# A change to a kernel

A Trainium2 kernel in raw Bass. Each change is traced through the code before it is run; then its result is given, and at the end why.

## The inputs

From the reference program:

~~~python
kernel_name = 'mk_xattn_ffn_d2_seqx_r8_412e62'
~~~

The reference program's inputs, by name, type and shape:

~~~text
x: float32 [8, 128, 256]
ctx_2048: float32 [8, 128, 256]
L0_xattn_encoding: float32 [2, 1, 1, 256, 8]
L0_xattn_Wq: float32 [128, 128]
L0_xattn_bq: float32 [128]
L0_xattn_Wk: float32 [128, 128]
L0_xattn_bk: float32 [128]
L0_xattn_Wv: float32 [128, 128]
L0_xattn_bv: float32 [128]
L0_xattn_Wm: float32 [128, 128]
L0_xattn_bm: float32 [128]
L0_ffn_router_weight: float32 [16, 256]
L0_ffn_e_bias: float32 [16]
L0_ffn_w_up: float32 [16, 256, 128]
L0_ffn_w_down: float32 [16, 128, 256]
L0_ffn_shared_up: float32 [256, 512]
L0_ffn_shared_down: float32 [512, 256]
L1_xattn_Wq: float32 [256, 256]
L1_xattn_Wk: float32 [256, 256]
L1_xattn_Wv: float32 [256, 256]
L1_ffn_W: float32 [256, 256]
L1_ffn_bias: float32 [256]
L1_ffn_rw1: float32 [64, 256]
L1_ffn_rb1: float32 [64]
L1_ffn_rw2: float32 [32, 64]
L1_ffn_rb2: float32 [32]
L1_ffn_A: float32 [16, 16, 256]
L1_ffn_B: float32 [16, 256, 16]
L1_ffn_gates: float32 [16]
~~~

## The kernel

This version passes the check below. Parts that the changes do not touch are left out, as marked.

~~~python
# ... lines 1 to 3 stand in the diff
import concourse.bass as bass
from concourse import mybir
F32 = mybir.dt.float32
BF16 = mybir.dt.bfloat16
I32 = mybir.dt.int32
ALU = mybir.AluOpType
ACT = mybir.ActivationFunctionType
AX_X = mybir.AxisListType.X
P = 128
NB = 8
D = 256
# ... lines 15 to 19 left out
ROWS = 64
# ... lines 21 to 23 left out
SETS = 3
PAIRS = 8
# ... lines 26 to 37 left out
TILES = SORTED + NE - 1
ROW_PAIRS = SORTED // 2
TILE_PAIRS = (TILES + 1) // 2
# ... lines 41 to 45 left out
        self.eng, self.sem, self.base, self.n = eng, sem, 0, 0
    def then(self, ins):
        self.n += 1
        ins.then_inc(self.sem, 1)
        self.eng.wait_ge(self.sem, self.base + self.n)
    def enter(self, i, per):
        self.start, self.per, self.base, self.n = self.base + self.n, per, self.base + self.n + i * per, 0
    def leave(self, times):
        assert self.n == self.per, self.n
        self.base, self.n = self.start + times * self.per, 0
def build(nc, t, out):
    with ExitStack() as ctx:
        def sb(name, shape, dt=F32):
            return ctx.enter_context(nc.sbuf_tensor(name, shape, dt))
        def sem(name):
            return ctx.enter_context(nc.semaphore(name))
        psum = ctx.enter_context(nc.psum_tensor("psum", [P, 8, 512], F32))
# ... lines 63 to 67 left out
        eye16 = sb("eye16", [P, P], BF16)
# ... lines 69 to 79 left out
        parts = [sb(f"parts{i}", [P, 2, 3, D], BF16) for i in range(2)]
        qstk = [sb(f"qstk{i}", [P, PAIRS, D], BF16) for i in range(SETS)]
        kstk = [sb(f"kstk{i}", [P, PAIRS, D], BF16) for i in range(SETS)]
# ... lines 83 to 97 left out
        rows = sb("rows", [P, 4 * NE + D])
# ... lines 99 to 106 left out
        gsum = sb("gsum", [P, NB, 4])
        hot_all = sb("hot_all", [P, 2, NB, NE])
        hot = [hot_all[:, i] for i in range(2)]
# ... lines 110 to 115 stand in the diff
        count_s = sb("count_s", [P, NE])
        begin = sb("begin", [P, NE + 1])
        begin_i = sb("begin_i", [1, 2, NE], I32)
# ... lines 119 to 163 left out
        misc_full = sem("misc_full")
        misc_free = sem("misc_free")
# ... lines 166 to 174 left out
        hi_done = sem("hi_done")
        rest_done = sem("rest_done")
        mid_done = sem("mid_done")
        lo_done = sem("lo_done")
        parts_out = [sem(f"parts_out{i}") for i in range(SETS)]
        stack_in = [[sem(f"stack_in{i}{h}") for h in range(2)] for i in range(SETS)]
        parts_c = [sem(f"parts_c{i}") for i in range(2)]
        keys_c = [[sem(f"keys_c{i}{h}") for h in range(2)] for i in range(SETS)]
        queries_c = [[sem(f"queries_c{i}{h}") for h in range(2)] for i in range(SETS)]
# ... lines 184 to 194 left out
        relu_done = sem("relu_done")
        a_done = sem("a_done")
        y_full = sem("y_full")
        y_free = sem("y_free")
# ... lines 199 to 211 left out
        const_ready = sem("const_ready")
# ... lines 213 to 226 left out
        t_full = sem("t_full")
        t_done = sem("t_done")
        u_full = sem("u_full")
# ... lines 230 to 235 stand in the diff
        gathered = [sem(f"gathered{i}") for i in range(NB)]
        xt_full = sem("xt_full")
        xt_free = sem("xt_free")
# ... lines 239 to 248 left out
        def misc(u):
            return psum[:, 4 + (u % 3 if u < A_END else u % 2), :]
        def exp_buf(k):
            return psum[:, 2 * (k % 2):2 * (k % 2) + 2, :]
        def pv_bank(i):
            return psum[:, 6 + i, :]
        def ffn_x(b):
            return (qstk if b < NB // 2 else kstk)[2][:].rearrange("p k n -> p (k n)").bitcast(F32)[
# ... lines 257 to 310 left out
        def count(uses, steps, flags, b):
            return sum(len(uses(spot, *flags(b))) for spot in range(2 * steps))
# ... lines 313 to 326 left out
        def first_use(start, uses, steps, flags, b):
            if isinstance(b, int):
                return start + sum(count(uses, steps, flags, x) for x in range(b))
            per = count(uses, steps, flags, 1)
            return start + count(uses, steps, flags, 0) - per + per * b
        CHUNK = NCH // 4
        FFN_IN = 16 * (2 * 4 + 2)
        B_EARLY = 6
# ... lines 335 to 341 stand in the diff
                   (6, 6): ("dh", 0), (7, 3): ("dlg", 0)}
        def c_uses(spot, o, m, t, pqk, late):
            u = [("v",)] if m and spot == 0 else []
            u += [("qT",)] if t and spot == 3 else []
            u += [("o",)] if o and spot == 4 else []
            u += [("xT",)] if pqk and spot == 5 else []
# ... lines 348 to 352 left out
        def c_index(flags, use):
            return [x for spot in range(2 * C_STEPS) for x in c_uses(spot, *flags)].index(use)
        C_FIRST = B_END + len(C_PRO)
        def c_base(b):
            return first_use(C_FIRST, c_uses, C_STEPS, c_flags, b)
        C_END = c_base(NB)
        D_USES = [("o",), ("dxT", 4), ("dxT", 5), ("dxT", 6), ("dxT", 7), ("dh", 1), ("dlg", 1)]
        def d_index(use):
            return C_END + D_USES.index(use)
        def xt_bank(b):
            return psum[:, 4 + b % 2, :]
        wm_bank, lg_bank, rank_bank = psum[:, 6, 0:D], psum[:, 7, 0:NB * NE], psum[:, 6, 0:P + NE]
        def y_banks(c):
            return psum[:, 2:4, :] if c == 0 else psum[:, 7:8, :]
        def shared_rows(c):
            first, n = SHARED_OF[c]
            return slice(first * P, (first + n) * P)
# ... lines 370 to 373 left out
        def parts_count(b):
            return 96 * (b // SETS + 1) + 16 * (b % SETS == 0)
# ... lines 376 to 381 left out
        def take_rest(eng, par):
            eng.tensor_tensor(qk_rest[:], qk[:], parts[par][:, :, 0, :], ALU.subtract).then_inc(rest_done, 1)
        def take_third(eng, par, tens=slice(0, 2)):
            eng.tensor_tensor(parts[par][:, tens, 2, :], qk_rest[:, tens, :], parts[par][:, tens, 1, :], ALU.subtract
                              ).then_inc(lo_done, 1)
        block = ctx.enter_context(nc.Block())
        @block.sync
        def _(sp):
# ... lines 390 to 405 left out
            def write_keys(src, par, done):
                for first, n in ((0, 3), (3, 2), (5, 1)):
                    sp.dma_start(by_channel(par, 1, first, n), src[:, 0:n, :]).then_inc(done, 16)
# ... lines 409 to 411 left out
            def read_stack(par, half, done):
                sp.dma_start(qstk[par][:, 4 * half:4 * half + 4, :], stack_rows(par, 0, half)).then_inc(done, 16)
                sp.dma_start(kstk[par][:, 4 * half:4 * half + 4, :], stack_rows(par, 1, half)).then_inc(done, 16)
            def first_to_dram():
                src = parts[0]
                sp.wait_ge(hi_done, 1)
                sp.dma_start(by_channel(0, 0, 0, 3), src[:, 0, 0:1, :].broadcast_to((P, 3, D))).then_inc(parts_out[0], 16)
                sp.dma_start(by_channel(0, 1, 0, 4)[:, 0:4:3, :], src[:, 1, 0:1, :].broadcast_to((P, 2, D))
                             ).then_inc(parts_out[0], 16)
                sp.dma_start(by_channel(0, 1, 5, 1), src[:, 1, 0:1, :]).then_inc(parts_out[0], 16)
                sp.wait_ge(mid_done, 1)
                sp.dma_start(by_channel(0, 0, 3, 2), src[:, 0, 1:2, :].broadcast_to((P, 2, D))).then_inc(parts_out[0], 16)
                sp.dma_start(by_channel(0, 1, 1, 4)[:, 0:4:3, :], src[:, 1, 1:2, :].broadcast_to((P, 2, D))
                             ).then_inc(parts_out[0], 16)
                sp.wait_ge(lo_done, 1)
                sp.dma_start(by_channel(0, 0, 5, 1), src[:, 0, 2:3, :]).then_inc(parts_out[0], 16)
                sp.dma_start(by_channel(0, 1, 2, 1), src[:, 1, 2:3, :]).then_inc(parts_out[0], 16)
            def parts_to_dram(b):
                sp.wait_ge(lo_done, b + 1)
                for half in range(2):
                    if b >= SETS:
                        sp.wait_ge(stack_in[b % SETS][half], 32 * (b // SETS))
                write_parts(parts[b % 2], b % SETS, parts_out[b % SETS])
            def stack_from_dram(b, half):
                sp.wait_ge(parts_out[b % SETS], parts_count(b))
                if b >= SETS:
                    sp.wait_ge(st_full, (b - SETS) * PAIRS + 4 * half + 4)
                read_stack(b % SETS, half, stack_in[b % SETS][half])
            def max_rows(b, half, ready):
                sp.wait_ge(misc_free, ready)
# ... lines 442 to 445 left out
            sp.wait_ge(fill_out, 16 * 2 * SETS)
            first_to_dram()
            sp.wait_ge(parts_out[0], parts_count(0))
            for half in range(2):
                sp.dma_start(qstk[0][:, 4 * half:4 * half + 4, :], stack_rows(0, 0, half)).then_inc(stack_in[0][half], 16)
# ... lines 451 to 466 left out
            for dst, name in ((wr, "wr"), (rows, "rows")):
# ... lines 468 to 473 left out
            def keys_c_to_dram(b):
                src = k_parts(b // 2)[:, b % 2]
                rows_c = key_scr[b].rearrange("(c t) n -> c t n", t=8)
                for first, n in ((0, 3), (3, 2), (5, 3)):
                    sp.dma_start(rows_c[:, first:first + n, :], src[:, 0:n, :]).then_inc(k_out, 16)
            def keys_c_from_dram(b):
                if b >= SETS:
                    sp.wait_ge(st_full, NB * PAIRS + (b - SETS) * C_STEPS + 4)
                for half in range(2):
                    sp.dma_start(kstk[b % SETS][:, 4 * half:4 * half + 4, :],
                                 key_scr[b].rearrange("(k r) n -> r k n", r=P)[:, 4 * half:4 * half + 4, :]
# ... lines 485 to 499 stand in the diff
            def load_pair(n):
                if n >= IN_DEPTH:
                    sp.wait_ge(t_full, n - IN_DEPTH + 1)
                sp.dma_start(tile_x(n).rearrange("p (t d) -> p t d", d=D), pair_rows(sorted_x, n)
                             ).then_inc(tile_in[n % IN_DEPTH], 16)
            def store_pair(n):
                sp.wait_ge(y_out, n + 1)
# ... lines 507 to 513 left out
            for n in range(TILE_PAIRS):
# ... lines 515 to 517 left out
                if n in (2, 6, 10, 12):
                    p = (2, 6, 10, 12).index(n)
                    sp.wait_ge(k_lo, p + 1)
                    keys_c_to_dram(2 * p)
                    keys_c_to_dram(2 * p + 1)
            for r in range(OUT_DEPTH):
                sp.wait_ge(y_stored[r], 16 * times_of(r, TILE_PAIRS, OUT_DEPTH))
            sp.wait_ge(k_out, 16 * 3 * NB)
# ... lines 526 to 532 stand in the diff
                queries_c_from_dram(b)
            for b in range(NB):
                sp.wait_ge(result, b + 1)
                sp.dma_start(out[b], xall[:, b, :]).then_inc(out_done, 16)
            sp.wait_ge(out_done, 16 * NB)
        @block.tensor
        def _(pe):
            def project(b, w, bank):
# ... lines 541 to 544 left out
                last.then_inc(misc_full, 1)
# ... lines 546 to 550 left out
            def max_scores(par, pair, banks):
                for nb in range(2):
                    for s in range(2):
                        rows = slice(ROWS * s, ROWS * s + ROWS)
                        last = nc.tensor.matmul(banks[s][:, nb * D:(nb + 1) * D],
                                                qstk[par][rows, pair, nb * P:(nb + 1) * P], kstk[par][rows, pair, :],
                                                start=True, stop=True)
                last.then_inc(misc_full, 2)
            def max_transpose(half, bank):
                o = bank.bitcast(BF16)
                for nb in range(2):
                    last = nc.tensor.transpose(o[0:24, nb * P:(nb + 1) * P],
                                               mpart[:, half, nb, :], eye16[:])
                last.then_inc(misc_full, 1)
            def scores(b, k, first=False):
# ... lines 566 to 569 left out
                for mb in range(2):
                    for s in range(2):
                        rows = slice(ROWS * s, ROWS * s + ROWS)
# ... lines 573 to 591 left out
            def turn_x(b):
                pe.wait_ge(xn_ready, NB + b + 1)
                if b < 2:
                    pe.wait_ge(misc_free, A_END)
# ... lines 596 to 603 left out
            nc.tensor.matmul(misc(0)[:, 0:1], wa[:, 5, :], cols[:, 4:5], start=True, stop=True).then_inc(misc_full, 1)
            for use in PROLOGUE[1:]:
                kind, b = use[0:2]
                u = PRO_AT[use]
                if u + banks_of(use) > 3:
                    pe.wait_ge(misc_free, u - 3 + banks_of(use))
# ... lines 610 to 615 left out
                elif kind == "v":
                    values(0, misc(u)).then_inc(misc_full, 1)
# ... lines 618 to 626 left out
            def a_use(use, bank, u):
                kind, b = use[0:2]
                late = any(u == A_AT["v+wm", x] + 3 for x in range(NB - 1))
                pe.wait_ge(misc_free, u - 3 + banks_of(use) + late)
                if kind == "max":
                    if use[2] % 4 == 0:
                        pe.wait_ge(stack_in[b % SETS][use[2] // 4], 32 * (b // SETS + 1))
# ... lines 634 to 643 left out
                else:
# ... lines 645 to 649 left out
                    last.then_inc(misc_full, 1)
# ... lines 651 to 665 left out
            def transposes(blocks, bank):
                for n, blk in enumerate(blocks):
                    last = nc.tensor.transpose(bank[:, n * P:(n + 1) * P], blk, eye[:])
                last.then_inc(misc_full, 1)
            def up(c, g):
                n = c * N_SHARED + g
                if n >= 2:
                    pe.wait_ge(relu_done, n - 1)
                else:
                    pe.wait_ge(k_raw, n + 1)
                if c == 2:
                    pe.wait_ge(r_done, TILE_PAIRS - 1 + n % 2)
# ... lines 678 to 682 left out
            def down(c, g):
# ... lines 684 to 689 left out
                for j in range(SHARED_OF[c][1]):
                    last = nc.tensor.matmul(y_banks(c)[:, j // 2, (j % 2) * D:(j % 2 + 1) * D],
                                            act2[n % 2][:, j * P:(j + 1) * P], wdn[:, NE + g, :],
                                            start=(g == 0 and j % 2 == 0), stop=(g == N_SHARED - 1),
                                            skip_group_check=True)
# ... lines 695 to 704 left out
            def rank():
                pe.wait_ge(const_ready, 2)
# ... lines 707 to 765 left out
            for n in range(2 * N_SHARED):
                down(n // N_SHARED, n % N_SHARED)
                if n + 2 < 2 * N_SHARED:
                    up((n + 2) // N_SHARED, (n + 2) % N_SHARED)
# ... lines 770 to 772 left out
            def d_use(kind, n, bank):
# ... lines 774 to 776 left out
                elif kind == "dh":
                    for s in range(2):
                        cols_of = slice(n * HALF + s * D, n * HALF + s * D + D)
# ... lines 780 to 782 left out
                    last.then_inc(misc_full, 1)
                else:
                    for j in range(4):
# ... lines 786 to 797 stand in the diff
                elif kind == "qT":
                    transposes([qkn[:, 0, f * P:(f + 1) * P] for f in range(2)], bank)
                elif kind == "v":
                    for f in range(2):
                        last = nc.tensor.matmul(bank[:, 0:D], ctx_all[:, b, f * P:(f + 1) * P], wc[:, f, 2 * D:3 * D],
                                                start=(f == 0), stop=(f == 1))
                    last.then_inc(misc_full, 1)
                else:
                    pe.wait_ge(o3_ready, NB + b + 1)
                    transposes([o3[:, f * P:(f + 1) * P] for f in range(2)], bank)
            def scores_c(b, k):
                par = b % SETS
                pe.wait_ge(exp_done, NB * PAIRS + b * C_STEPS + k)
# ... lines 811 to 817 stand in the diff
                            at, rows = 2 * pp + ch, slice(ROWS * s, ROWS * s + ROWS)
                            last = nc.tensor.matmul(exp_buf(k)[:, s, at * P:(at + 1) * P],
                                                    kstk[par][rows, 2 * k + pp, ch * P:(ch + 1) * P],
                                                    qstk[par][rows, 2 * k + pp, ch * P:(ch + 1) * P],
# ... lines 822 to 837 left out
            def turn(n):
# ... lines 839 to 841 left out
                for t_ in range(2):
                    for f in range(2):
                        last = nc.tensor.transpose(psum[:, 6 + n % 2, (2 - 2 * t_ + f) * P:(3 - 2 * t_ + f) * P],
# ... lines 845 to 859 left out
            def tile_down(n, experts):
                pe.wait_ge(s_done, n + 1)
                if n >= 2:
                    pe.wait_ge(y_out, n - 1)
                for t_, tile in enumerate(tiles_of(n)):
                    w = wdn[:, bass.ds(experts[tile], 1), :].rearrange("p o d -> p (o d)")
                    last = nc.tensor.matmul(psum[:, 2 + n % 2, t_ * D:(t_ + 1) * D],
# ... lines 867 to 870 left out
            for n in range(-2, TILE_PAIRS):
                if n == -1:
                    pe.wait_ge(y_free, 2)
                if n + 2 < ROW_PAIRS:
                    turn(n + 2)
                if 0 <= n + 1 < TILE_PAIRS:
# ... lines 877 to 881 left out
            for n in range(2 * N_SHARED - 2, 3 * N_SHARED):
                if n >= 2 * N_SHARED:
                    down(2, n - 2 * N_SHARED)
# ... lines 885 to 900 stand in the diff
                n = 0
                for spot in range(2 * C_STEPS):
                    step = spot // 2
                    if spot % 2:
                        pv_c(b, b0 % 2, step)
                    elif step < C_STEPS - 1:
                        scores_c(b, step + 1)
                    elif m:
                        scores_c(b + 1, 0)
                    for kind, *what in c_uses(spot, *flags):
                        u = c_base(b) + n
                        if kind in ("dxT", "dh", "dlg"):
                            pe.wait_ge(misc_free, u - 1 if kind == "dxT" else u)
                            d_use(kind, what[0], misc(u))
                            n += 1
                            continue
                        pe.wait_ge(misc_free, u - 1)
                        c_use(kind, b + AHEAD[kind], (b0 + AHEAD[kind]) % 2, misc(c_base(b0) + n), u)
# ... lines 919 to 924 left out
            def ring(use):
                u = d_index(use)
                if use[0] == "o":
                    pe.wait_ge(misc_free, u - 1)
                    c_use("o", NB - 1, 1, misc(u), u)
                else:
                    pe.wait_ge(misc_free, u - 1 if use[0] == "dxT" else u)
# ... lines 932 to 954 left out
            pe.wait_ge(misc_free, C_END)
# ... lines 956 to 985 left out
        def _(act):
# ... lines 987 to 990 left out
            def first_parts(b):
                act.wait_ge(qk_ready, b + 2)
                if b >= 2:
                    act.wait_ge(parts_out[(b - 2) % SETS], parts_count(b - 2))
                nc.scalar.copy(parts[b % 2][:, :, 0, :], qk[:]).then_inc(hi_done, 1)
            def second_parts(b):
                act.wait_ge(rest_done, b + 1)
                nc.scalar.copy(parts[b % 2][:, :, 1, :], qk_rest[:]).then_inc(mid_done, 1)
            def take_values(b):
                u = A_AT["v+wm", b - 1]
                act.wait_ge(misc_full, u + 1)
# ... lines 1002 to 1009 left out
            act.dma_start(eye16[:], t["eye16"]).then_inc(eye_in, 16)
            act.dma_start(ctx_all[:, 2, :], t["ctx"][2]).then_inc(ctx_in[2], 16)
            act.drain().then_inc(exp_done, 1)
# ... lines 1013 to 1018 left out
            act.wait_ge(parts_out[0], parts_count(0))
# ... lines 1020 to 1037 left out
            def activate(c, g):
# ... lines 1039 to 1041 left out
                nc.scalar.activation(rel[n % 2][:, 0:width], psum[:, n % 2, 0:width], ACT.Relu).then_inc(relu_done, 1)
                act.wait_ge(relu_done, n + 1)
# ... lines 1044 to 1052 left out
            def square_keys(p):
                act.wait_ge(k_full, p + 1)
                nc.scalar.activation(k_squares(p), psum[:, p, :], ACT.Square).then_inc(k_squared, 1)
                nc.scalar.copy(k_flat(p), psum[:, p, :]).then_inc(k_raw, 1)
# ... lines 1057 to 1062 left out
            def keys_mid(p):
                act.wait_ge(k_rest, p + 1)
                nc.scalar.copy(k_parts(p)[:, :, 1, :], qk_rest[:]).then_inc(k_mid, 1)
            def take_weights(n):
                if n >= 2:
                    act.wait_ge(u_full, n - 1)
                for t_, tile in enumerate(tiles_of(n)):
                    w = wup[:, :, bass.ds(experts[tile], 1), :].rearrange("p f o i -> p f (o i)")
                    last = nc.scalar.copy(tile_w(n, t_).rearrange("p (f i) -> p f i", f=2), w)
                last.then_inc(w_done, 1)
            for p in range(CTX_PAIRS):
                act.wait_ge(cT_full, p + 1)
                nc.scalar.copy(ctx_all[:, 2 * p:2 * p + 2, :].rearrange("p t n -> p (t n)"), psum[:, 4 + p % 2, :]
# ... lines 1076 to 1079 left out
            for n in range(2 * N_SHARED):
                activate(n // N_SHARED, n % N_SHARED)
# ... lines 1082 to 1085 left out
            for n in range(TILE_PAIRS):
                if n + 1 < TILE_PAIRS:
# ... lines 1088 to 1090 left out
                nc.scalar.activation(rel[n % 2][:, 0:wide], psum[:, n % 2, 0:wide], ACT.Relu).then_inc(r_done, 1)
# ... lines 1092 to 1096 left out
                if n in (3, 7, 10):
                    keys_mid((n + 1) // 4 + n // 10)
                if n in (5, 8):
# ... lines 1100 to 1107 stand in the diff
                nc.scalar.activation(log_s[:], ss[b % 2][:], ACT.Ln, bias=eps_v[:, b:b + 1], scale=1.0
                                     ).then_inc(log_done, 1)
                act.wait_ge(log_done, 2 * b + 1)
                nc.scalar.activation(guess[b % 2][:, 0, :], log_s[:], ACT.Exp, bias=lead[:], scale=-0.5
# ... lines 1112 to 1134 stand in the diff
                                     ).then_inc(eh_done, 1)
            def gap_exp(c):
                act.wait_ge(gap_done, c + 1)
                nc.scalar.activation(top_i[:, 0:4], top_i[:, 0:4], ACT.Exp).then_inc(egap_done, 1)
            def slot_c(b0, i, shape):
                b = b0 + 2 * i
                o, m, t2, pqk, late = flags = c_flags(shape)
                for k in range(C_STEPS):
                    act.wait_ge(st_full, NB * PAIRS + b * C_STEPS + k + 1)
                    nc.scalar.activation(prob[k % 2][:], exp_buf(k).rearrange("p a n -> p (a n)"), ACT.Exp,
                                         scale=SCALE).then_inc(exp_done, 1)
                    if shape == 7 and k == 0:
                        silu_exp(0, c_base(6) + c_index(c_flags(6), ("dh", 0)))
# ... lines 1148 to 1160 stand in the diff
            for b in (5, 6, 7):
                slot_c(b, 0, b)
            def take_wxa(b):
# ... lines 1164 to 1166 left out
                nc.scalar.copy(wxaT[b % 2][:], psum[:, 6 + b % 2, 0:D].rearrange("p (f n) -> p f n", f=2)
# ... lines 1168 to 1176 left out
        def _(pool):
            steps = Steps(pool, pool_step)
            def rotate(ready):
                pool.wait_ge(misc_free, ready)
                add_factors(nc.gpsimd)
            def rest(b, par):
                pool.wait_ge(hi_done, b + 1)
                take_rest(nc.gpsimd, par)
            def third(b, par):
                pool.wait_ge(mid_done, b + 1)
                take_third(nc.gpsimd, par)
            def negate(ready, half):
                pool.wait_ge(misc_free, ready)
                part = [mpart[:, half].rearrange("n b (s q p) -> n b s q p", s=2, q=3)[:, :, :, q, :] for q in range(3)]
# ... lines 1191 to 1195 left out
                nc.gpsimd.tensor_tensor(part[2], m, zero, ALU.add).then_inc(neg_done, 1)
# ... lines 1197 to 1200 left out
            nc.gpsimd.drain().then_inc(qk_ready, 1)
# ... lines 1202 to 1228 left out
            for b in range(NB):
# ... lines 1230 to 1233 left out
                if b + 3 < NB:
                    rotate(A_AT["k", b + 3] + 1)
                    rest(b + 3, (b + 3) % 2)
                    if b + 4 < NB:
                        pool.wait_ge(misc_free, PRO_AT["q", 2] + 1 if b == 0 else A_AT["q", b + 2] + 1)
# ... lines 1239 to 1242 left out
            divide(NB - 1)
            nc.gpsimd.memset(ones16[:], 1.0)
            for g in range(4):
# ... lines 1246 to 1257 stand in the diff
            for b in range(NB):
                for k in range(2):
                    nc.gpsimd.indirect_dma_start(sorted_x, row_of(slots, k, b), ffn_x(b), None).then_inc(scattered, 16)
# ... lines 1261 to 1268 left out
            def third_c(b):
                pool.wait_ge(mid_done, NB + b + 1)
                take_third(nc.gpsimd, b % 2, 0)
            pool.wait_ge(y_slots_ready, 1)
            for r in range(OUT_DEPTH):
                pool.wait_ge(y_stored[r], 16 * times_of(r, TILE_PAIRS, OUT_DEPTH))
# ... lines 1275 to 1282 left out
        def _(dve):
# ... lines 1284 to 1321 left out
            def factors(ten, bank):
# ... lines 1323 to 1326 left out
                last.then_inc(misc_free, 1)
# ... lines 1328 to 1330 left out
            def row_max(pair, s, bank):
                half, p4 = pair // 4, pair % 4
                nc.vector.tensor_reduce(mx[:, half, :, 4 * s + p4:4 * s + p4 + 1],
                                        bank.rearrange("n (b m) -> n b m", b=2), AX_X, ALU.max).then_inc(misc_free, 1)
            def take_maxT(half, bank):
                nc.vector.tensor_copy(mT[:, half, :], bank.bitcast(BF16)[0:24, 0:D]).then_inc(misc_free, 1)
# ... lines 1337 to 1360 left out
            nc.vector.tensor_copy(fill[:, 1, 0], cols[:, 7:8].broadcast_to((P, D))).then_inc(fill_set, 1)
            dve.wait_ge(rope_in, 16)
            steps.then(nc.vector.tensor_scalar(rope[:, 1, :], rope[:, 1, :], cols[:, 6:7], None, ALU.mult))
            for use in PROLOGUE:
                kind, b = use[0:2]
                u = PRO_AT[use]
                dve.wait_ge(misc_full, u + banks_of(use))
                if kind == "cb":
                    nc.vector.tensor_scalar(cb[:], misc(u)[:, 0:1], cols[:, 5:6], None, ALU.add).then_inc(misc_free, 1)
                elif kind == "v":
                    take_values(0, misc(u)).then_inc(misc_free, 1)
# ... lines 1372 to 1376 left out
                else:
# ... lines 1378 to 1380 left out
                    if (kind, b) == ("q", 0):
                        dve.wait_ge(misc_free, u + 1)
# ... lines 1383 to 1386 left out
                        dve.wait_ge(hi_done, 1)
                        take_rest(nc.vector, 0)
                        bn_stats_of(FIRST + 2, 2)
                        dve.wait_ge(mid_done, 1)
# ... lines 1391 to 1395 left out
            def a_use(use, bank, u):
                kind, b = use[0:2]
                dve.wait_ge(misc_full, u + banks_of(use))
# ... lines 1399 to 1412 left out
                else:
                    if b + 1 < NB:
                        dve.wait_ge(v_taken, b + 1)
                    if b:
                        add_output(b - 1, bank).then_inc(misc_free, 1)
                    else:
                        nc.vector.drain().then_inc(misc_free, 1)
            for b in range(NB):
                for spot in range(2 * PAIRS):
# ... lines 1422 to 1439 left out
                    if spot == 9 and b == NB - 1:
                        dve.wait_ge(misc_free, A_AT["v+wm", b] + 1)
# ... lines 1442 to 1491 left out
            dve.wait_ge(const_ready, 1)
# ... lines 1493 to 1537 left out
            def expert_weights():
# ... lines 1539 to 1547 left out
                steps.then(nc.vector.tensor_tensor(weight[:], weight[:], top[1][:].unsqueeze(1).broadcast_to((P, 2, NB)),
# ... lines 1549 to 1551 left out
            def add_shared(c):
                dve.wait_ge(y_full, c + 1)
                first, n = SHARED_OF[c]
                for j in range(n):
                    b = first + j
# ... lines 1557 to 1559 left out
                last.then_inc(y_free, 1)
            def take_turned(n):
                dve.wait_ge(t_full, n + 1)
                nc.vector.tensor_copy(tile_xT(n), psum[:, 6 + n % 2, :]).then_inc(t_done, 1)
            def take_tile_y(n):
# ... lines 1565 to 1567 left out
                nc.vector.tensor_copy(used(tile_y(n), n), used(psum[:, 2 + n % 2, :], n)).then_inc(y_out, 1)
            def add_experts(first, n):
                for b in range(first, first + n):
                    dve.wait_ge(gathered[b], 32)
                for k in range(2):
                    for b in range(first, first + n):
                        last = nc.vector.scalar_tensor_tensor(
# ... lines 1575 to 1582 stand in the diff
                steps.then(last)
                steps.then(nc.vector.tensor_scalar(eps_v[:, first:first + n], mv[:, first:first + n, 1],
                                                   HD * RMS_EPS, HD * RMS_EPS * LN_EPS, ALU.mult, ALU.add))
            def center(b, par):
# ... lines 1587 to 1590 left out
            def reduce_keys(p):
                dve.wait_ge(k_squared, p + 1)
                return nc.vector.tensor_reduce(rope_ab[:, 0, 1, 64 * p:64 * p + 64].unsqueeze(2), heads(k_squares(p)),
                                               AX_X, ALU.add)
            def scale_keys(p):
                dve.wait_ge(k_raw, p + 1)
                nc.vector.tensor_tensor(heads(k_flat(p)), heads(k_flat(p)), rope_ab[:, 0, 0, 64 * p:64 * p + 64
                                        ].unsqueeze(2).broadcast_to((P, 64, HD)), ALU.mult).then_inc(k_scaled, 1)
            def rest_keys(p):
# ... lines 1600 to 1602 left out
                nc.vector.tensor_tensor(qk_rest[:], psum[:, 4 + p % 2, :].rearrange("p (t n) -> p t n", t=2),
                                        k_parts(p)[:, :, 0, :], ALU.subtract).then_inc(k_rest, 1)
            def sum_squares(b):
                dve.wait_ge(sq_done, b + 1)
                nc.vector.tensor_reduce(ss[b % 2][:].unsqueeze(2), heads(sq[:, 0:D]), AX_X, ALU.add
                                        ).then_inc(ss_ready, 1)
            def scale_queries(b, bank):
                dve.wait_ge(guessed, b + 1)
                w, w2 = guess[b % 2][:, 0, :], guess[b % 2][:, 1, :]
                steps.then(nc.vector.scalar_tensor_tensor(out=rs[:], in0=ss[b % 2][:], scalar=eps_v[:, b:b + 1], in1=w2,
                                                          op0=ALU.add, op1=ALU.mult))
                steps.then(nc.vector.scalar_tensor_tensor(out=rs[:], in0=rs[:], scalar=3 * HD / KAPPA, in1=w,
                                                          op0=ALU.subtract, op1=ALU.mult, reverse0=True))
                nc.vector.tensor_tensor(heads(qkn[:, 0]), heads(bank[:, 0:D]),
                                        rs[:].unsqueeze(2).broadcast_to((P, 32, HD)), ALU.mult).then_inc(misc_free, 1)
            def c_use(kind, par, bank, b):
                if kind == "xT":
                    nc.vector.tensor_copy(xT1[:], bank[:, 0:D].rearrange("p (f n) -> p f n", f=2)
                                          ).then_inc(misc_free, 1)
                elif kind == "q":
                    sum_squares(b)
                    if b == 2:
                        attend_norm(3, 1)
                    elif 3 <= b < 7:
                        attend_norm(b + 1, 1)
                        center(b + 1, (b + 1) % 2)
                    scale_queries(b, bank)
                elif kind == "qT":
                    dve.wait_ge(hi_done, NB + b + 1)
                    dve.wait_ge(lo_done, NB + b)
                    if b == 0:
                        dve.wait_ge(k_lo, CTX_PAIRS)
                    nc.vector.tensor_tensor(qk_rest[:, 0, :], bank[:, 0:D], parts[par][:, 0, 0, :], ALU.subtract
                                            ).then_inc(misc_free, 1)
                elif kind == "v":
                    nc.vector.tensor_copy(vt[par][:].rearrange("m a h r -> m (a h) r")[:, :, 8:16],
                                          bank[:, 0:D].rearrange("m (h d) -> m h d", d=HD)).then_inc(misc_free, 1)
                else:
                    nc.vector.tensor_tensor(rows_of(b), bank[:, 0:D], rows_of(b), ALU.add).then_inc(misc_free, 1)
            def divide_c(b, i):
# ... lines 1643 to 1647 left out
                steps.then(nc.vector.tensor_tensor(
                    o2[:, i * P:(i + 1) * P].rearrange("p (n g d) -> p g n d", n=4, d=HD),
                    cells[:, :, 0:HD].rearrange("p (g n) d -> p g n d", g=4),
                    den[:, 0:16].rearrange("p (g n) -> p g n", g=4).unsqueeze(3).broadcast_to((P, 4, 4, HD)), ALU.mult))
# ... lines 1652 to 1660 stand in the diff
            rsqrt(rope_ab[:, 0, 0, :], rope_ab[:, 0, 1, :], 1.0 / HD, RMS_EPS, D, (qk[:, 0, :], qk[:, 1, :]))
            for p in range(CTX_PAIRS):
                scale_keys(p)
            for c in range(2):
                add_shared(c)
            dve.wait_ge(y_free, 2)
            for n in range(TILE_PAIRS + 2):
# ... lines 1668 to 1671 left out
                if n in (1, 4, 8, 11):
                    rest_keys((1, 4, 8, 11).index(n))
            expert_weights()
            attend_norm(0, 1)
            center(0, 0)
            c_pro(("v", 0))
# ... lines 1678 to 1692 stand in the diff
                    nc.vector.tensor_copy(xnT[:, :, n * P:(n + 1) * P],
                                          bank[:, 0:D].rearrange("p (f n) -> p f n", f=2)).then_inc(misc_free, 1)
                    if n % 4 < 2:
                        normalize(n + 2, n % 2)
                elif kind == "dh":
# ... lines 1698 to 1701 left out
                    nc.vector.tensor_tensor(eh[:], eh[:], zh[:], ALU.mult).then_inc(misc_free, 1)
                else:
                    lg = sel_s[:, 0:4, :]
                    h0, h1 = hot[0][:, 0:4, :], hot[1][:, 0:4, :]
                    for q in range(2):
                        row = rows[:, (q + 1) * NE:(q + 2) * NE].unsqueeze(1).broadcast_to((P, 4, NE))
# ... lines 1708 to 1714 left out
                    if n == 0:
                        nc.vector.drain().then_inc(misc_free, 1)
                    else:
                        weights_of(1)
            def weights_of(c):
# ... lines 1720 to 1727 left out
                if c:
                    ins.then_inc(misc_free, 1)
                    dve.wait_ge(misc_free, d_index(("dlg", 1)) + 1)
                else:
                    steps.then(ins)
            def slot_c(b0, i, shape):
# ... lines 1734 to 1738 left out
                for spot in range(2 * C_STEPS):
                    if spot in (3, 7):
                        divide_c(b, spot // 7)
                    for kind, *what in c_uses(spot, *flags):
                        dve.wait_ge(misc_full, c_base(b) + n + 1)
# ... lines 1744 to 1762 left out
            def ring(use):
                u = d_index(use)
                dve.wait_ge(misc_full, u + 1)
# ... lines 1766 to 1784 left out
            dve.wait_ge(misc_free, d_index(("o",)) + 1)
# ... lines 1786 to 1811 left out
    half, p4, s, d = np.meshgrid(np.arange(2), np.arange(4), np.arange(2), np.arange(HD), indexing="ij")
# ... lines 1813 to 1824 left out
    one = (((np.arange(P) % 16) >= 5) & ((np.arange(P) % 16) < 11)).astype(np.float32)
# ... lines 1826 to 1867 left out
~~~

## The check

Each version is built for the chip and then run in the instruction-level simulator with its race detector on. The run must end, and the outputs must be finite and agree with the reference within bounds. A version can fail by a data race, a semaphore race, a deadlock, NaN or inf, wrong values, a read of memory that it has not written, or a refusal by the build. The simulator fills memory that was never written with NaN and refuses most reads of bytes that still belong to an earlier tile.

## Change 1, to the kernel above

~~~diff
--- before.py
+++ after.py
@@ -1,3 +1,4 @@
+import itertools
 import math
 from contextlib import ExitStack
 import numpy as np
@@ -110,6 +111,7 @@
         hot16 = sb("hot16", [P, NB, NE], BF16)
         before = sb("before", [P, P], BF16)
         ones16 = sb("ones16", [P, P], BF16)
+        place = sb("place", [P, 3, 32, 8], BF16)
         work_no = sb("work_no", [1, TILES, NE - 1])
         earlier = sb("earlier", [P, 4, 4])
         beats = sb("beats", [P, 2, NB, 4, 4])
@@ -230,6 +232,10 @@
         w_done = sem("w_done")
         r_done = sem("r_done")
         s_done = sem("s_done")
+        place_ready = sem("place_ready")
+        placed = sem("placed")
+        stacked_a = sem("stacked_a")
+        stacked_v = sem("stacked_v")
         d_full = sem("d_full")
         y_out = sem("y_out")
         y_stored = [sem(f"y_stored{i}") for i in range(OUT_DEPTH)]
@@ -335,7 +341,16 @@
         N_SHARED = NCH - NE
         SHARED_OF = ((0, 4), (4, 2), (6, 2))
         B_END = A_END
-        C_PRO = [("v", 0), ("xT", 0), ("q", 0), ("xT", 1), ("qT", 0), ("q", 1), ("xT", 2), ("qT", 1), ("q", 2)]
+        C_PRO = [("v", 0), ("xT", 0), ("q", 0), ("xT", 1), ("q", 1), ("qT", 0), ("qT", 1), ("xT", 2), ("q", 2)]
+        C_GONE = [("v", 0), ("xT", 0), ("xT", 1), ("q", 0), ("qT", 0), ("q", 1), ("qT", 1), ("xT", 2), ("q", 2)]
+        C_BANK = {("v", 0): 4, ("xT", 0): 5, ("q", 0): 6, ("xT", 1): 0, ("q", 1): 1, ("qT", 0): 2, ("xT", 2): 3,
+                  ("qT", 1): 2, ("q", 2): 4 + (B_END + 8) % 2}
+        def pro_bank(kind, b):
+            return psum[:, C_BANK[kind, b], :]
+        def pro_full(kind, b):
+            return B_END + C_PRO.index((kind, b)) + 1
+        def pro_gone(kind, b):
+            return B_END + C_GONE.index((kind, b)) + 1
         C_STEPS = 4
         AHEAD = {"v": 1, "o": -1, "xT": 3, "q": 3, "qT": 2}
         D_EARLY = {(5, 6): ("dxT", 0), (5, 7): ("dxT", 1), (6, 1): ("dxT", 2), (6, 2): ("dxT", 3),
@@ -485,15 +500,15 @@
                                  ).then_inc(keys_c[b % SETS][half], 16)
             def queries_c_to_dram(b):
                 src = parts[b % 2][:, 0]
-                if b >= SETS:
+                if b > SETS:
                     for half in range(2):
-                        sp.wait_ge(queries_c[b % SETS][half], 16 * (b // SETS))
+                        sp.wait_ge(queries_c[b % SETS][half], 16 * ((b - 1) // SETS))
                 for part, (first, n, made) in enumerate(((0, 3, hi_done), (3, 2, mid_done), (5, 1, lo_done))):
                     sp.wait_ge(made, NB + b + 1)
                     sp.dma_start(by_channel(b % SETS, 0, first, n), src[:, part:part + 1, :].broadcast_to((P, n, D))
                                  ).then_inc(parts_c[b % 2], 16)
             def queries_c_from_dram(b):
-                sp.wait_ge(parts_c[b % 2], 48 * (b // 2 + 1))
+                sp.wait_ge(parts_c[b % 2], 48 * ((b + 1) // 2))
                 for half in range(2):
                     sp.dma_start(qstk[b % SETS][:, 4 * half:4 * half + 4, :], stack_rows(b % SETS, 0, half)
                                  ).then_inc(queries_c[b % SETS][half], 16)
@@ -526,7 +541,7 @@
             for b in range(2):
                 sp.wait_ge(gathered[b], 32)
                 keys_c_from_dram(b)
-            for b in range(NB):
+            for b in range(1, NB):
                 if b >= 2:
                     keys_c_from_dram(b)
                 queries_c_to_dram(b)
@@ -786,12 +801,12 @@
                         last = nc.tensor.matmul(bank[:, j * NE:(j + 1) * NE], eh[:, (j % 2) * P:(j % 2 + 1) * P],
                                                 w2[:, j // 2, :], start=True, stop=True)
                     last.then_inc(misc_full, 1)
-            def c_use(kind, b, par, bank, u):
+            def c_use(kind, b, par, bank, x_taken):
                 if kind == "xT":
                     pe.wait_ge(xn_ready, 2 * NB + b + 1)
                     transposes([xn[par][:, f * P:(f + 1) * P] for f in range(2)], bank)
                 elif kind == "q":
-                    pe.wait_ge(misc_free, u)
+                    pe.wait_ge(misc_free, x_taken)
                     for f in range(2):
                         last = nc.tensor.matmul(bank[:, 0:D], xT1[:, f, :], wc[:, f, 0:D], start=(f == 0), stop=(f == 1))
                     last.then_inc(misc_full, 1)
@@ -811,7 +826,12 @@
                 if k == 0:
                     for half in range(2):
                         pe.wait_ge(keys_c[par][half], 16 * (b // SETS + 1))
-                        pe.wait_ge(queries_c[par][half], 16 * (b // SETS + 1))
+                        if b:
+                            pe.wait_ge(queries_c[par][half], 16 * ((b + SETS - 1) // SETS))
+                if b == 0 and k < 2:
+                    pe.wait_ge(stacked_a, k + 1)
+                    pe.wait_ge(stacked_v, k + 1)
+                    pe.wait_ge(misc_free, pro_gone("q", 1) if k == 0 else pro_gone("xT", 2))
                 for pp in range(2):
                     for ch in range(2):
                         for s in range(2):
@@ -885,16 +905,38 @@
                 if n + 2 < 3 * N_SHARED:
                     up(2, n + 2 - 2 * N_SHARED)
             pe.wait_ge(k_rest, CTX_PAIRS)
-            for n, (kind, b) in enumerate(C_PRO):
-                u = B_END + n
-                if n >= 2:
-                    pe.wait_ge(misc_free, u - 1)
-                c_use(kind, b, b % 2, misc(u), u)
+            def place_queries(part, made):
+                pe.wait_ge(made, NB + 1)
+                for g, kp in itertools.product(range(4), range(2)):
+                    rows = slice(32 * g, 32 * g + 32)
+                    last = nc.tensor.matmul(psum[:, 4 + g, kp * D:(kp + 1) * D],
+                                            place[rows, part, 16 * kp:16 * kp + 16, :].rearrange("c l t -> c (l t)"),
+                                            parts[0][rows, 0, part, :], start=(part == 0 and kp == 0), stop=(part == 2),
+                                            skip_group_check=True)
+                    if part == 2 and kp == 1:
+                        last.then_inc(placed, 1)
+            def pro_use(kind, b):
+                c_use(kind, b, b % 2, pro_bank(kind, b), pro_gone("xT", b))
+            pro_use("v", 0)
+            pro_use("xT", 0)
+            pro_use("q", 0)
+            pe.wait_ge(relu_done, 3 * N_SHARED)
+            pro_use("xT", 1)
+            pro_use("q", 1)
+            pe.wait_ge(misc_free, pro_gone("q", 0))
+            pe.wait_ge(y_out, TILE_PAIRS)
+            pro_use("qT", 0)
+            pe.wait_ge(place_ready, 1)
+            pe.wait_ge(y_free, 3)
+            place_queries(0, hi_done)
+            place_queries(1, mid_done)
+            place_queries(2, lo_done)
+            pe.wait_ge(misc_free, pro_gone("q", 1))
+            pro_use("qT", 1)
+            pro_use("xT", 2)
             pe.wait_ge(r_done, TILE_PAIRS)
-            pe.wait_ge(y_out, TILE_PAIRS)
-            pe.wait_ge(relu_done, 3 * N_SHARED)
-            pe.wait_ge(y_free, 3)
             scores_c(0, 0)
+            pro_use("q", 2)
             def slot_c(b0, i, shape):
                 b = b0 + 2 * i
                 o, m, t2, pqk, late = flags = c_flags(shape)
@@ -1100,8 +1142,8 @@
                     keys_hi(2 + n // 8)
             for g in range(N_SHARED):
                 activate(2, g)
-            def squares(b, u, bank):
-                act.wait_ge(misc_full, u + 1)
+            def squares(b, full, bank):
+                act.wait_ge(misc_full, full)
                 nc.scalar.activation(sq[:, 0:D], bank[:, 0:D], ACT.Square).then_inc(sq_done, 1)
             def guess_roots(b):
                 act.wait_ge(ss_ready, b + 1)
@@ -1112,23 +1154,34 @@
                                      ).then_inc(log_done, 1)
                 act.wait_ge(log_done, 2 * b + 2)
                 nc.scalar.activation(guess[b % 2][:, 1, :], guess[b % 2][:, 0, :], ACT.Square).then_inc(guessed, 1)
-            def first_parts_c(u, bank, par, gone):
-                act.wait_ge(misc_full, u + 1)
-                if gone is not None:
+            def first_parts_c(full, bank, par, gone):
+                act.wait_ge(misc_full, full)
+                if gone == 0:
+                    act.wait_ge(placed, 4)
+                elif gone is not None:
                     act.wait_ge(parts_c[par], gone * 48)
                 nc.scalar.copy(parts[par][:, 0, 0, :], bank[:, 0:D]).then_inc(hi_done, 1)
-            def second_parts_c(u, par):
-                act.wait_ge(misc_free, u + 1)
+            def second_parts_c(gone, par):
+                act.wait_ge(misc_free, gone)
                 nc.scalar.copy(parts[par][:, 0, 1, :], qk_rest[:, 0, :]).then_inc(mid_done, 1)
-            for n, (kind, b) in enumerate(C_PRO):
-                u = B_END + n
-                if kind == "q":
-                    squares(b, u, misc(u))
-                    guess_roots(b)
-                elif kind == "qT":
-                    act.wait_ge(parts_out[b % 2], parts_count(NB - 2 + b))
-                    first_parts_c(u, misc(u), b % 2, None)
-                    second_parts_c(u, b % 2)
+            def stack_placed(g):
+                act.wait_ge(placed, g + 1)
+                nc.scalar.copy(qstk[0][:, 2 * g:2 * g + 2, :].rearrange("p k n -> p (k n)"), psum[:, 4 + g, :]
+                               ).then_inc(stacked_a, 1)
+            def pro_split(b):
+                act.wait_ge(parts_out[b], parts_count(NB - 2 + b))
+                first_parts_c(pro_full("qT", b), pro_bank("qT", b), b, None)
+                second_parts_c(pro_gone("qT", b), b)
+            squares(0, pro_full("q", 0), pro_bank("q", 0))
+            guess_roots(0)
+            squares(1, pro_full("q", 1), pro_bank("q", 1))
+            pro_split(0)
+            guess_roots(1)
+            for g in (0, 2):
+                stack_placed(g)
+            pro_split(1)
+            squares(2, pro_full("q", 2), pro_bank("q", 2))
+            guess_roots(2)
             def silu_exp(c, u):
                 act.wait_ge(misc_full, u + 1)
                 nc.scalar.activation(eh[:], misc(u)[:, 0:D], ACT.Exp, bias=nrb1[:, 1:2], scale=-1.0
@@ -1148,13 +1201,13 @@
                     if shape == 7 and k == 3:
                         gap_exp(0)
                     if t2 and k == 0 and shape:
-                        squares(b + 2, c_base(b) - 1, misc(c_base(b0) - 1))
+                        squares(b + 2, c_base(b), misc(c_base(b0) - 1))
                         guess_roots(b + 2)
                     if t2 and k == 2:
                         n = c_index(flags, ("qT",))
-                        first_parts_c(c_base(b) + n, misc(c_base(b0) + n), b0 % 2, (b0 + 2) // 2 + i)
+                        first_parts_c(c_base(b) + n + 1, misc(c_base(b0) + n), b0 % 2, (b0 + 1) // 2)
                     if t2 and k == 3:
-                        second_parts_c(c_base(b) + c_index(flags, ("qT",)), b0 % 2)
+                        second_parts_c(c_base(b) + c_index(flags, ("qT",)) + 1, b0 % 2)
             slot_c(0, 0, 0)
             for b in range(1, 5):
                 slot_c(b, 0, 1)
@@ -1246,12 +1299,18 @@
                 nc.gpsimd.memset(earlier[:, g, g:4], 0.0)
                 if g:
                     nc.gpsimd.memset(earlier[:, g, 0:g], 1.0)
+            nc.gpsimd.memset(place[:], 0.0)
             nc.gpsimd.iota(work_no[:], [[1, TILES], [0, NE - 1]], base=-NE, channel_multiplier=0,
                            allow_small_or_imprecise_dtypes=True)
             nc.gpsimd.drain().then_inc(const_ready, 1)
             pool.wait_ge(const_ready, 1)
             nc.gpsimd.affine_select(before[:], ones16[:], [[1, P]], ALU.is_gt, 0.0, base=0, channel_multiplier=-1
                                     ).then_inc(const_ready, 1)
+            for g, (part, (first, n)) in itertools.product(range(4), enumerate(((0, 3), (3, 2), (5, 1)))):
+                rows_g = slice(32 * g, 32 * g + 32)
+                last = nc.gpsimd.tensor_copy(place[rows_g, part, :, first:first + n],
+                                             eye16[rows_g, rows_g].unsqueeze(2).broadcast_to((32, 32, n)))
+            last.then_inc(place_ready, 1)
             def row_of(table, k, b):
                 return bass.IndirectOffsetOnAxis(table[:, k * NB + b:k * NB + b + 1], 0)
             pool.wait_ge(slots_ready, 1)
@@ -1575,8 +1634,9 @@
                             out=xall[:, b, :], in0=gather_buf(b, k), scalar=weight[:, k, b:b + 1], in1=xall[:, b, :],
                             op0=ALU.mult, op1=ALU.add)
                     steps.then(last)
-            def attend_norm(first, n):
-                add_experts(first, n)
+            def attend_norm(first, n, added=False):
+                if not added:
+                    add_experts(first, n)
                 steps.then(bn_stats_of(first, n))
                 for b in range(first, first + n):
                     last = nc.vector.bn_aggr(mv[:, b, :], stats[:, b, :])
@@ -1652,9 +1712,12 @@
                 if i == 1:
                     nc.vector.transpose(o3[:], o2[:]).then_inc(o3_ready, 1)
             def c_pro(use):
-                n = C_PRO.index(use)
-                dve.wait_ge(misc_full, B_END + n + 1)
-                c_use(use[0], use[1] % 2, misc(B_END + n), use[1])
+                dve.wait_ge(misc_full, pro_full(*use))
+                c_use(use[0], use[1] % 2, pro_bank(*use), use[1])
+            def stack_placed(g):
+                dve.wait_ge(placed, g + 1)
+                nc.vector.tensor_copy(qstk[0][:, 2 * g:2 * g + 2, :].rearrange("p k n -> p (k n)"), psum[:, 4 + g, :]
+                                      ).then_inc(stacked_v, 1)
             for p in range(CTX_PAIRS - 1):
                 reduce_keys(p)
             steps.then(reduce_keys(CTX_PAIRS - 1))
@@ -1678,15 +1741,20 @@
             c_pro(("xT", 0))
             attend_norm(1, 1)
             center(1, 1)
+            sum_squares(0)
+            c_pro(("xT", 1))
+            scale_queries(0, pro_bank("q", 0))
             add_shared(2)
-            c_pro(("q", 0))
-            c_pro(("xT", 1))
+            sum_squares(1)
             c_pro(("qT", 0))
-            attend_norm(2, 1)
+            scale_queries(1, pro_bank("q", 1))
+            add_experts(2, 1)
+            c_pro(("qT", 1))
+            for g in (1, 3):
+                stack_placed(g)
+            attend_norm(2, 1, added=True)
             center(2, 0)
-            c_pro(("q", 1))
             c_pro(("xT", 2))
-            c_pro(("qT", 1))
             c_pro(("q", 2))
             def d_use(kind, n, bank):
                 if kind == "dxT":
~~~

### Trace

1. The hunks, in order.
- Import of `itertools`; new SBUF `place` [P, 3, 32, 8] BF16; semaphores `place_ready`, `placed`, `stacked_a`, `stacked_v`.
- `C_PRO` reordered; new `C_GONE`, `C_BANK` (banks 4, 5, 6, 0, 1, 2, 3, 2, then 4 or 5), `pro_full`, `pro_gone`.
- SP: `queries_c` and `parts_c` counts shifted; the query loop starts at b = 1.
- PE: `c_use` takes `x_taken`; `scores_c` waits on `stacked_a`, `stacked_v`, `misc_free`; the prologue is unrolled; `place_queries` writes banks 4 to 7.
- ACT: explicit counts for `squares`, `first_parts_c`, `second_parts_c`; `stack_placed` for g = 0, 2; `pro_split`.
- Pool: memset and twelve copies into `place`.
- DVE: `attend_norm(added=)`, `stack_placed` for g = 1, 3, new prologue order.

2. `misc_full` and `misc_free`, counted from B = B_END. PE fills in the order v0, xT0, q0, xT1, q1, qT0, qT1, xT2, q2, which is `C_PRO`: B+1 to B+9. DVE frees in the order v0, xT0, xT1, `scale_queries(0)`, qT0, `scale_queries(1)`, qT1, xT2, q2, which is `C_GONE`. Both lists match the code.

3. Does the prologue deadlock? PE's q0 needs free B+2 (xT0). DVE's `sum_squares(0)` needs ACT's `squares(0)`, which needs full B+3. q1 needs B+3 (xT1). qT0 needs B+4. `place_queries(0)` needs `hi_done` 9 from `pro_split(0)` and `y_free` 3 from `add_shared(2)`. `mid_done` 9 needs free B+5. ACT's `guess_roots(1)` precedes `stack_placed(0)` and feeds `scale_queries(1)` (B+6), which PE needs for qT1. DVE's `c_pro(("qT", 1))` waits `hi_done` 10, which ACT gives after `placed` 3; PE gives that earlier. Each wait has its producer upstream.

4. Is bank 2 safe between qT0 and qT1? ACT's read is covered by `hi_done` 9, DVE's by B+5; PE waits `pro_gone("q", 1)` = B+6 before qT1. `qkn[:, 0]`: `scale_queries(1)` overwrites it after `c_pro(("qT", 0))` waited full B+6, so PE's qT0 read is complete. Ordered on both sides.

5. Are banks 4 to 7 free for `place_queries`? Banks 4, 5, 6 were freed at B+1, B+2, B+4, and PE waited `pro_gone("q", 0)` = B+4. ACT's `squares(0)` read of bank 6 precedes `sq_done`, which DVE waited on. Bank 7 is `y_banks(2)`, closed by `pe.wait_ge(y_free, 3)`. Each row group g writes its own bank 4+g, as the Trainium skill, "TensorE: Matmul & The Clock Gate", lays out for row tiles. lhsT is 32 × 128, rhs 32 × 256, both starting at partition 32g.

6. The flags: `start=(part == 0 and kp == 0)`. The Trainium skill, "PSUM — Partial Sum Buffer", states that a first matmul clears the written-bits of the whole bank on the quadrants it writes, and that a later matmul overwrites where bits are clear. kp = 0 covers 128 partitions; kp = 1 overwrites columns 256 to 511; parts 1 and 2 add. Each output row 8l + t receives one part and zeros from the others, with t in 0–2, 3–4, 5 as in the DMA ranges. Rows t = 6, 7 become zero; what the fill there held is in lines left out.

7. Who writes `place` first? Pool: `memset(place[:], 0.0)`, then `drain().then_inc(const_ready, 1)` and its wait, then the copies. Only the last copy increments `place_ready`. The Trainium skill, "GPSIMD Engine Reference", warns that cores run ahead of each other, but each core takes instructions in order and an instruction completes only when all eight cores have signalled; the copies write disjoint bytes. Whether Pool waited on `eye_in` before reading `eye16` lies in lines left out.

8. `placed` and `stacked_*`. `placed` counts g = 0..3 from matmuls that complete in order. `scores_c(0, 0)` reads pairs 0, 1 (g = 0); k = 1 waits `stacked_a` 2 and `stacked_v` 2, which covers pairs 4 to 7 for k = 2, 3. `pro_use("q", 2)` writes bank 4 or 5 after `scores_c(0, 0)` waited both counters at 1. Slot 0's "v" goes to the other of banks 4, 5, also covered. `pv_c` on banks 6, 7 comes at spot 1, after `scores_c(0, 1)` at spot 0, so the stack copies have finished.

9. `exp_buf` against the new banks. `exp_buf(0)` is banks 0, 1 (xT1, q1): wait B+6. `exp_buf(1)` is banks 2, 3 (qT1, xT2): wait B+8; ACT's read of bank 2 precedes `hi_done` 10, which DVE waited on before B+7. Both close.

10. SP counts. `parts_c[1]`: b = 1, 3, 5, 7 give 48, 96, 144, 192, equal to `48 * ((b + 1) // 2)`. `parts_c[0]`: b = 2, 4, 6 give 48, 96, 144. `queries_c` par 0: b = 3, 6 give 16, 32; PE waits (3+2)//3 = 1 and 8//3 = 2; par 1: b = 1, 4, 7 give 1, 2, 3; par 2: 1, 2. The rewrite wait: b = 4, 5 need 16, b = 6 needs 16, b = 7 needs 32. ACT `gone` = (b0+1)//2: b0 = 1 waits `parts_c[1]` 48, b0 = 2 waits `parts_c[0]` 48, b0 = 5 waits 144; b0 = 0 waits `placed` 4. All agree. The b = 3 load into `qstk[0]` follows `keys_c_from_dram(3)`, which waits `st_full` 68.

11. The moved `sq` accesses. `squares(1)` writes `sq[:, 0:D]` after full B+5. `sum_squares(0)` reads it. PE's q1 waited B+3, given by DVE's xT1 copy, issued after `sum_squares(0)` on the same in-order queue. `squares(2)` follows B+8 in the same way. `ss[0]` is rewritten only after `guessed` 1. Ordered.

12. `qk_rest[:, 0, :]`. DVE's qT1 waits `lo_done` 9, so Pool's `third_c(0)` and ACT's mid copy are done. The placement of `third_c` among the gathers is left out.

13. The reordered DVE tail. `add_experts(2, 1)` ends in `steps.then`, so `bn_stats_of(2, 1)` reads finished data. It waits `gathered[2]`. `center(2, 0)` rewrites `xn[0]`, last read by xT0 at B+2. `add_shared(2)` covers rows 6, 7. `xT1` is rewritten by `c_pro(("xT", 1))` after full B+4, hence after q0, and by xT2 after full B+8. In `slot_c` the unchanged call still passes `u` as `x_taken`.

14. Does writing `qstk[0]` from engines collide? Aliases of `qstk[0]` (tile or gather buffers) are defined in lines left out. DVE and ACT copies follow `placed`, which follows `y_out` and `y_free` 3. The removed waits `r_done`, `relu_done`, `y_out`, `y_free` all reappear: `relu_done` before bank 0, `y_out` before bank 2.

15. Weighing. The printed lines show no count mismatch, cycle or unordered pair. The riskiest new access is the write into banks 4 to 7 by `place_queries` and its reuse by `pv_c`, closed by `pe.wait_ge(y_free, 3)` and the two `stacked_*` waits at k = 1. The forecast is a pass; the remaining risk is a data race in omitted lines.

Verdict before the run: it passes the check (chance of passing: 66 in 100).

### Result

The version failed with a data race.

~~~text
RaceCondition: Serialization hazard (Pool instruction with Q7 core 2 reading SBUF partitions 32-47 then Pool instruction with Q7 core 0 reading SBUF partitions 32-47): the earlier instruction is Pool instruction #158 and engine Pool is only synchronized with Pool instructions through #157 when the current instruction issues; two Q7 cores both reading, or both writing, the same 16 SBUF partitions at the same time can corrupt data and hang the Pool engine (seen on trn2 hardware). Make the Pool engine wait for the earlier instruction's completion before it issues the current one.
Earlier instruction:
I-4793 :  PL TensorScalarAffineSelect wait:S[const_ready]>=1 out=[dt.bfloat16@before_set:[[128, 128], [1, 128]]] in=[R[Pool_zero], dt.bfloat16@ones16_set:[[128, 128], [1, 128]]] base=0 pattern=[[1, 128]] channel_multiplier=-1 compare_op=AluOpType.is_gt fill_value=nan  update:S[const_ready]++1
Current instruction:
I-4797 :  PL TensorCopy out=[dt.bfloat16@place_set+24576:[[768, 32], [8, 32], [1, 3]]] in=[dt.bfloat16@eye16_set+4128:[[128, 32], [1, 32], [0, 3]]] 
~~~

## Trying a fix

The earlier instruction is the `affine_select` into `before`: it reads `ones16` on 128 partitions, so core 2 has 32-47. The current one is the g = 1, part 0 copy: offset 4128 = 32 * 128 + 32 in `eye16`, start partition 32, so its core 0 has 32-47. Pool waited only for `const_ready` 1, from the drain; the select raises it to 2. g = 0 starts at partition 0 and keeps the core mapping; the added slices at 32, 64 and 96 set the fault off. Disjoint writes, step 7's argument, do not help. A repair must supply the select's completion: wait for 2 before the loop. The same slip lies behind it: the copies at 96-127 precede full-width Pool work, and no wait of Pool between them follows `place_ready`. Waiting for `place_ready` after the loop closes that.

~~~diff
--- before.py
+++ after.py
@@ -1307,4 +1307,5 @@
             nc.gpsimd.affine_select(before[:], ones16[:], [[1, P]], ALU.is_gt, 0.0, base=0, channel_multiplier=-1
                                     ).then_inc(const_ready, 1)
+            pool.wait_ge(const_ready, 2)
             for g, (part, (first, n)) in itertools.product(range(4), enumerate(((0, 3), (3, 2), (5, 1)))):
                 rows_g = slice(32 * g, 32 * g + 32)
@@ -1312,4 +1313,5 @@
                                              eye16[rows_g, rows_g].unsqueeze(2).broadcast_to((32, 32, n)))
             last.then_inc(place_ready, 1)
+            pool.wait_ge(place_ready, 1)
             def row_of(table, k, b):
                 return bass.IndirectOffsetOnAxis(table[:, k * NB + b:k * NB + b + 1], 0)
~~~

Both waits are on Pool's own earlier increments, so neither can form a cycle. Among the copies, groups of 32 put cores 0 and 1 on new partitions each time, so no two cores share 16 partitions. The first wait closes the reported pair and the second the return to full-width instructions. The remaining risk is a fault hidden so far: an alias of `qstk[0]` written by the stack copies, or the contents of rows 6 and 7. Chance of passing: 73 in 100.

The patched version passed the check.

The run confirms that the two waits together clear the message; the patched version was not run on a chip. It cures the fault and keeps the whole change. `pool.wait_ge(const_ready, 2)` gives up the overlap of the select with the copies. No run tested `pool.wait_ge(place_ready, 1)` alone, so that need is likely, not proven.

## Why change 1 failed

The rule comes from the message: two Q7 cores must not both read, or both write, the same 16 partitions at once, even in different tensors. The Trainium skill, "GPSIMD Engine Reference", says that consecutive Pool instructions are no barrier between the cores. Before the change, the next printed Pool line after the select was `pool.wait_ge(slots_ready, 1)`, with no copy at another start partition between. The message reports corruption and hangs seen on trn2.

The trace in hindsight. Step 7 went wrong. It cited the warning that cores run ahead of each other and closed it with "each core takes instructions in order" and "the copies write disjoint bytes". That compared the copies with the memset, with each other and with the wait on `place_ready`, but not with `affine_select` directly before them. It assumed that disjoint bytes are enough and that a copy on `rows_g` = 32:64 runs on the cores that serve those partitions in a full-width instruction. The printed code showed the gap: `.then_inc(const_ready, 1)` is followed at once by the copy loop, and nine of the twelve copies start at partition 32, 64 or 96. The step did not look at the full-width Pool work after the loop either. Step 15's claim of no "unordered pair" is therefore false, and it ranked the PSUM banks as the main risk. Step 14 also misreads the diff in one place: `pe.wait_ge(r_done, TILE_PAIRS)` is an unchanged context line, and of the four waits it names only those on `y_out`, `relu_done` and `y_free` were removed and placed elsewhere; this slip has no part in the failure.

To carry over. When two Pool compute instructions have operands with different start partitions, work out which 16 partitions each Q7 core has in each of them, counting from the operand's start. If two different cores both read, or both write, the same 16 partitions, check that Pool waits for the earlier instruction's completion before it issues the later one, even if the two touch different tensors.
